# Second-layer-norm prologue: loads and statistics of tile pair 1 moved ahead of the last hop's second half (sync queue, vector engine and the two shared schedules)

A Trainium2 kernel in raw Bass, reviewed for correctness before it was run.

## The reference

~~~python
import numpy as np
import jax
import jax.numpy as jnp
def _softmax(x, axis=-1):
    return jax.nn.softmax(x, axis=axis)
def _gelu(x):
    return jax.nn.gelu(x, approximate=True)
def _silu(x):
    return jax.nn.silu(x)
def _sigmoid(x):
    return jax.nn.sigmoid(x)
def _layernorm(x, axis=-1, eps=1e-05):
    m = jnp.mean(x, axis=axis, keepdims=True)
    v = jnp.var(x, axis=axis, keepdims=True)
    return (x - m) / jnp.sqrt(v + eps)
def _scatter_add(tgt, idx, src, axis=0):
    return tgt.at[idx].add(src)
def _segment_sum(src, seg, n):
    return jax.ops.segment_sum(src, seg, n)
kernel_name = 'mk_gnn_ffn_d2_gnn_r8_7cca6f'
def setup_inputs(seed: int=0):
    np.random.seed(seed)
    _w = jnp.asarray
    def _rec_inputs():
        import jax
        import jax.numpy as jnp
        _gk = jax.random.key(seed)
        x = -0.0003747 + 1 * jax.random.normal(jax.random.fold_in(_gk, 1), (1250, 1024), jnp.float32)
        _s = jax.random.randint(jax.random.fold_in(_gk, 2), (10000,), 0, 1250, jnp.int32)
        _d = jax.random.randint(jax.random.fold_in(_gk, 3), (10000,), 0, 1250, jnp.int32)
        _loop = jnp.arange(1250, dtype=jnp.int32)
        src = jnp.concatenate([_s, _d, _loop])
        dst = jnp.concatenate([_d, _s, _loop])
        _o = jnp.argsort(dst, stable=True)
        src = src[_o]
        dst = dst[_o]
        return (x, src, dst)
    x, src, dst = _rec_inputs()
    def _L0_gnn_setup():
        import jax, jax.numpy as jnp
        import numpy as np
        N_DIAS = 64
        L = 60
        N = N_DIAS * L
        E = N_DIAS * L * (L - 1)
        D = 1024
        H = 512
        K = 4
        def _build_edges():
            idx = np.arange(L)
            src = np.repeat(idx, L)
            dst = np.tile(idx, L)
            m = src != dst
            src, dst = (src[m], dst[m])
            offs = (np.arange(N_DIAS) * L)[:, None]
            row = (src[None, :] + offs).reshape(-1)
            col = (dst[None, :] + offs).reshape(-1)
            return (row.astype(np.int32), col.astype(np.int32))
        key = jax.random.key(seed)
        k0, k1, k2 = jax.random.split(key, 3)
        row, col = _build_edges()
        return {'emotions_feat': jax.random.normal(k0, (N, D), jnp.float32), 'W1': jax.random.normal(k1, (D, H), jnp.float32) * 0.02, 'b1': jnp.zeros((H,), jnp.float32), 'Wg': jax.random.normal(k2, (K, 2 * H, 1), jnp.float32) * 0.02, 'bg': jnp.zeros((K, 1), jnp.float32), 'row': jnp.asarray(row), 'col': jnp.asarray(col)}
    _L0_gnn_all = _L0_gnn_setup()
    _L0_gnn_in = {k: v for k, v in _L0_gnn_all.items() if k in ('W1', 'b1', 'Wg', 'bg')}
    del _L0_gnn_all
    def _L0_ffn_setup():
        import jax, jax.numpy as jnp
        import numpy as np
        B, C, D, O = (4, 512, 1024, 1024)
        PROJ = 256
        RANKS = [1, 2, 4, 8]
        E = len(RANKS)
        CLAMP_MAX = float(np.log(1.0 / 0.01))
        def _l2norm(v, axis):
            return v / jnp.maximum(jnp.linalg.norm(v, axis=axis, keepdims=True), 1e-12)
        key = jax.random.key(seed)
        ks = jax.random.split(key, 16)
        inp = {'x': jax.random.normal(ks[0], (B, C, D), dtype=jnp.float32), 'W': jax.random.normal(ks[1], (O, D), dtype=jnp.float32) / np.sqrt(D), 'Wp': jax.random.normal(ks[2], (PROJ, D), dtype=jnp.float32) / np.sqrt(D), 'bp': jnp.zeros((PROJ,), dtype=jnp.float32), 'sim': jax.random.normal(ks[3], (PROJ, E), dtype=jnp.float32) * 0.01, 'temp': jnp.full((1,), np.log(1.0 / 0.5), dtype=jnp.float32)}
        for i, r in enumerate(RANKS):
            inp[f'Wd{i}'] = jax.random.normal(ks[4 + 2 * i], (r, D), dtype=jnp.float32) / r
            inp[f'Wu{i}'] = jax.random.normal(ks[5 + 2 * i], (O, r), dtype=jnp.float32) * 0.01
        return inp
    _L0_ffn_all = _L0_ffn_setup()
    _L0_ffn_in = {k: v for k, v in _L0_ffn_all.items() if k in ('W', 'Wp', 'bp', 'sim', 'temp', 'Wd0', 'Wu0', 'Wd1', 'Wu1', 'Wd2', 'Wu2', 'Wd3', 'Wu3')}
    del _L0_ffn_all
    def _L1_gnn_setup():
        import jax, jax.numpy as jnp
        import numpy as np
        N_NODES = 3125
        N_EDGES = 50000
        D = 1024
        def _sage_layer(h, edge_src, edge_dst, deg_inv, W_self, W_neigh, b):
            msg = h[edge_src]
            agg = jax.ops.segment_sum(msg, edge_dst, num_segments=h.shape[0])
            mean = agg * deg_inv[:, None]
            return h @ W_self + mean @ W_neigh + b
        key = jax.random.key(seed)
        ks = jax.random.split(key, 8)
        s = 1.0 / np.sqrt(D)
        return {'x': jax.random.normal(ks[0], (N_NODES, D), dtype=jnp.float32), 'edge_src': jax.random.randint(ks[1], (N_EDGES,), 0, N_NODES, dtype=jnp.int32), 'edge_dst': jax.random.randint(ks[2], (N_EDGES,), 0, N_NODES, dtype=jnp.int32), 'W_self0': jax.random.normal(ks[3], (D, D), dtype=jnp.float32) * s, 'W_neigh0': jax.random.normal(ks[4], (D, D), dtype=jnp.float32) * s, 'b0': jnp.zeros((D,), dtype=jnp.float32), 'W_self1': jax.random.normal(ks[5], (D, D), dtype=jnp.float32) * s, 'W_neigh1': jax.random.normal(ks[6], (D, D), dtype=jnp.float32) * s, 'b1': jnp.zeros((D,), dtype=jnp.float32)}
    _L1_gnn_all = _L1_gnn_setup()
    _L1_gnn_in = {k: v for k, v in _L1_gnn_all.items() if k in ('W_self0', 'W_neigh0', 'b0', 'W_self1', 'W_neigh1', 'b1')}
    del _L1_gnn_all
    def _L1_ffn_setup():
        import jax, jax.numpy as jnp
        import numpy as np
        DIM = 1024
        NUM_EXPERTS = 8
        HIDDEN = 512
        CAP_FACTOR = 2.0
        B, S = (4, 256)
        key = jax.random.key(seed)
        ks = jax.random.split(key, 6)
        scale_r = 1.0 / np.sqrt(DIM)
        scale_1 = 1.0 / np.sqrt(DIM)
        scale_2 = 1.0 / np.sqrt(HIDDEN)
        return {'x': jax.random.normal(ks[0], (B, S, DIM), dtype=jnp.float32), 'router_w': jax.random.uniform(ks[1], (NUM_EXPERTS, DIM), jnp.float32, -scale_r, scale_r), 'w1': jax.random.uniform(ks[2], (NUM_EXPERTS, DIM, HIDDEN), jnp.float32, -scale_1, scale_1), 'b1': jax.random.uniform(ks[3], (NUM_EXPERTS, HIDDEN), jnp.float32, -scale_1, scale_1), 'w2': jax.random.uniform(ks[4], (NUM_EXPERTS, HIDDEN, DIM), jnp.float32, -scale_2, scale_2), 'b2': jax.random.uniform(ks[5], (NUM_EXPERTS, DIM), jnp.float32, -scale_2, scale_2)}
    _L1_ffn_all = _L1_ffn_setup()
    _L1_ffn_in = {k: v for k, v in _L1_ffn_all.items() if k in ('router_w', 'w1', 'b1', 'w2', 'b2')}
    del _L1_ffn_all
    return {'x': x, 'src': src, 'dst': dst, 'L0_gnn_W1': _L0_gnn_in['W1'], 'L0_gnn_b1': _L0_gnn_in['b1'], 'L0_gnn_Wg': _L0_gnn_in['Wg'], 'L0_gnn_bg': _L0_gnn_in['bg'], 'L0_ffn_W': _L0_ffn_in['W'], 'L0_ffn_Wp': _L0_ffn_in['Wp'], 'L0_ffn_bp': _L0_ffn_in['bp'], 'L0_ffn_sim': _L0_ffn_in['sim'], 'L0_ffn_temp': _L0_ffn_in['temp'], 'L0_ffn_Wd0': _L0_ffn_in['Wd0'], 'L0_ffn_Wu0': _L0_ffn_in['Wu0'], 'L0_ffn_Wd1': _L0_ffn_in['Wd1'], 'L0_ffn_Wu1': _L0_ffn_in['Wu1'], 'L0_ffn_Wd2': _L0_ffn_in['Wd2'], 'L0_ffn_Wu2': _L0_ffn_in['Wu2'], 'L0_ffn_Wd3': _L0_ffn_in['Wd3'], 'L0_ffn_Wu3': _L0_ffn_in['Wu3'], 'L1_gnn_W_self0': _L1_gnn_in['W_self0'], 'L1_gnn_W_neigh0': _L1_gnn_in['W_neigh0'], 'L1_gnn_b0': _L1_gnn_in['b0'], 'L1_gnn_W_self1': _L1_gnn_in['W_self1'], 'L1_gnn_W_neigh1': _L1_gnn_in['W_neigh1'], 'L1_gnn_b1': _L1_gnn_in['b1'], 'L1_ffn_router_w': _L1_ffn_in['router_w'], 'L1_ffn_w1': _L1_ffn_in['w1'], 'L1_ffn_b1': _L1_ffn_in['b1'], 'L1_ffn_w2': _L1_ffn_in['w2'], 'L1_ffn_b2': _L1_ffn_in['b2']}
def reference(x, src, dst, L0_gnn_W1, L0_gnn_b1, L0_gnn_Wg, L0_gnn_bg, L0_ffn_W, L0_ffn_Wp, L0_ffn_bp, L0_ffn_sim, L0_ffn_temp, L0_ffn_Wd0, L0_ffn_Wu0, L0_ffn_Wd1, L0_ffn_Wu1, L0_ffn_Wd2, L0_ffn_Wu2, L0_ffn_Wd3, L0_ffn_Wu3, L1_gnn_W_self0, L1_gnn_W_neigh0, L1_gnn_b0, L1_gnn_W_self1, L1_gnn_W_neigh1, L1_gnn_b1, L1_ffn_router_w, L1_ffn_w1, L1_ffn_b1, L1_ffn_w2, L1_ffn_b2):
    import jax
    import jax.numpy as jnp
    def _L0_gnn_ref(emotions_feat, W1, b1, Wg, bg, row, col):
        import jax, jax.numpy as jnp
        import numpy as np
        N_DIAS = 64
        L = 60
        N = N_DIAS * L
        E = N_DIAS * L * (L - 1)
        D = 1024
        H = 512
        K = 4
        def _build_edges():
            idx = np.arange(L)
            src = np.repeat(idx, L)
            dst = np.tile(idx, L)
            m = src != dst
            src, dst = (src[m], dst[m])
            offs = (np.arange(N_DIAS) * L)[:, None]
            row = (src[None, :] + offs).reshape(-1)
            col = (dst[None, :] + offs).reshape(-1)
            return (row.astype(np.int32), col.astype(np.int32))
        n = emotions_feat.shape[0]
        x1 = emotions_feat @ W1 + b1
        h = x1.shape[1]
        deg = jax.ops.segment_sum(jnp.ones_like(col, x1.dtype), col, num_segments=n)
        dis = jnp.clip(deg, 1.0) ** (-0.5)
        norm = dis[row] * dis[col]
        gnn = x1
        for k in range(Wg.shape[0]):
            Wi, Wj = (Wg[k, :h], Wg[k, h:])
            x_i = gnn[col]
            x_j = gnn[row]
            alpha = jnp.tanh(x_i @ Wi + x_j @ Wj + bg[k])
            msg = norm[:, None] * alpha * x_j
            agg = jax.ops.segment_sum(msg, col, num_segments=n)
            gnn = gnn + agg
        return jnp.concatenate([x1, gnn], axis=1)
    def _L0_ffn_ref(x, W, Wp, bp, sim, temp, Wd0, Wu0, Wd1, Wu1, Wd2, Wu2, Wd3, Wu3):
        import jax, jax.numpy as jnp
        import numpy as np
        B, C, D, O = (4, 512, 1024, 1024)
        PROJ = 256
        RANKS = [1, 2, 4, 8]
        E = len(RANKS)
        CLAMP_MAX = float(np.log(1.0 / 0.01))
        def _l2norm(v, axis):
            return v / jnp.maximum(jnp.linalg.norm(v, axis=axis, keepdims=True), 1e-12)
        base = jnp.einsum('bcd,od->bco', x, W)
        xf = x.reshape(-1, x.shape[-1])
        proj = _l2norm(xf @ Wp.T + bp, axis=1)
        simn = _l2norm(sim, axis=0)
        scale = jnp.exp(jnp.minimum(temp, CLAMP_MAX))
        logits = proj @ simn * scale
        lw = jax.nn.softmax(logits, axis=1)
        top1 = jnp.argmax(lw, axis=1)
        ret = jnp.where(jnp.arange(E)[None, :] == top1[:, None], lw, 0.0)
        ret = ret.reshape(x.shape[0], x.shape[1], E)
        downs = (Wd0, Wd1, Wd2, Wd3)
        ups = (Wu0, Wu1, Wu2, Wu3)
        l = jnp.stack([jnp.einsum('bcr,or->bco', jnp.einsum('bcd,rd->bcr', x, d), u) for d, u in zip(downs, ups)], axis=2)
        res = jnp.sum(ret[..., None] * l, axis=2)
        return base + res
    def _L1_gnn_ref(x, edge_src, edge_dst, W_self0, W_neigh0, b0, W_self1, W_neigh1, b1):
        import jax, jax.numpy as jnp
        import numpy as np
        N_NODES = 3125
        N_EDGES = 50000
        D = 1024
        def _sage_layer(h, edge_src, edge_dst, deg_inv, W_self, W_neigh, b):
            msg = h[edge_src]
            agg = jax.ops.segment_sum(msg, edge_dst, num_segments=h.shape[0])
            mean = agg * deg_inv[:, None]
            return h @ W_self + mean @ W_neigh + b
        N = x.shape[0]
        deg = jax.ops.segment_sum(jnp.ones_like(edge_dst, dtype=x.dtype), edge_dst, num_segments=N)
        deg_inv = 1.0 / jnp.maximum(deg, 1.0)
        h = jax.nn.relu(_sage_layer(x, edge_src, edge_dst, deg_inv, W_self0, W_neigh0, b0))
        out = _sage_layer(h, edge_src, edge_dst, deg_inv, W_self1, W_neigh1, b1)
        return out
    def _L1_ffn_ref(x, router_w, w1, b1, w2, b2):
        import jax, jax.numpy as jnp
        import numpy as np
        DIM = 1024
        NUM_EXPERTS = 8
        HIDDEN = 512
        CAP_FACTOR = 2.0
        B, S = (4, 256)
        Bz, Sz, Dz = x.shape
        E = router_w.shape[0]
        capacity = max(1, int(Sz * CAP_FACTOR / E) + 1)
        scores = jax.nn.softmax(jnp.einsum('bsd,ed->bse', x, router_w), axis=-1)
        scores_t = jnp.swapaxes(scores, 1, 2)
        gate_vals, sel_idx = jax.lax.top_k(scores_t, capacity)
        b_idx = jnp.arange(Bz)[:, None, None]
        tokens = x[b_idx, sel_idx]
        h = jnp.einsum('becd,edh->bech', tokens, w1) + b1[None, :, None, :]
        h = jax.nn.gelu(h, approximate=False)
        y = jnp.einsum('bech,ehd->becd', h, w2) + b2[None, :, None, :]
        gated = y * gate_vals[..., None]
        out = jnp.zeros_like(x).at[b_idx, sel_idx].add(gated)
        return out
    x = x + _L0_gnn_ref(_layernorm(x, axis=-1), L0_gnn_W1, L0_gnn_b1, L0_gnn_Wg, L0_gnn_bg, src, dst)
    x = x + _L0_ffn_ref(_layernorm(x, axis=-1)[None], L0_ffn_W, L0_ffn_Wp, L0_ffn_bp, L0_ffn_sim, L0_ffn_temp, L0_ffn_Wd0, L0_ffn_Wu0, L0_ffn_Wd1, L0_ffn_Wu1, L0_ffn_Wd2, L0_ffn_Wu2, L0_ffn_Wd3, L0_ffn_Wu3)[0]
    x = x + _L1_gnn_ref(_layernorm(x, axis=-1), src, dst, L1_gnn_W_self0, L1_gnn_W_neigh0, L1_gnn_b0, L1_gnn_W_self1, L1_gnn_W_neigh1, L1_gnn_b1)
    x = x + _L1_ffn_ref(_layernorm(x, axis=-1)[None], L1_ffn_router_w, L1_ffn_w1, L1_ffn_b1, L1_ffn_w2, L1_ffn_b2)[0]
    return x
_drawn_inputs = setup_inputs
def setup_inputs(seed=0):
    import zlib
    import numpy as np
    out = dict(_drawn_inputs(seed))
    spreads = {'L0_gnn_b1': (0.0, 0.1),
     'L0_gnn_bg': (0.0, 0.1),
     'L0_ffn_bp': (0.0, 0.8),
     'L1_gnn_b0': (0.0, 0.1),
     'L1_gnn_b1': (0.0, 0.1)}
    factors = {'L0_ffn_Wd1': 2.735,
     'L0_ffn_Wu1': 2.868,
     'L0_ffn_Wd2': 4.062,
     'L0_ffn_Wu2': 4.25,
     'L0_ffn_Wd3': 8.0,
     'L0_ffn_Wu3': 7.979,
     'L1_ffn_b1': 56.033,
     'L1_ffn_b2': 8.0}
    for name, (base, spread) in spreads.items():
        noise = np.random.default_rng([zlib.crc32(name.encode()), seed]).standard_normal(out[name].shape)
        drawn = base * np.exp(spread * noise) if base else spread * noise
        out[name] = jnp.asarray(drawn.astype(out[name].dtype))
    for name, factor in factors.items():
        out[name] = (out[name] * factor).astype(out[name].dtype)
    return out
~~~

## The kernel before

This version passed the check below.

Parts that the change does not touch are left out, as marked.

~~~python
from contextlib import ExitStack, contextmanager
import concourse.bass as bass
from concourse import mybir
from concourse.alu_op_type import AluOpType as ALU
ACT = mybir.ActivationFunctionType
F32, F16, I32 = mybir.dt.float32, mybir.dt.float16, mybir.dt.int32
AX_X = mybir.AxisListType.X
NODES, D = 1250, 1024
NT, TP = 10, 128
NP = NT * TP
CC = 512
assert NP >= NODES + 2
P = 128
KT = D // P
H = 512
HOPS = 4
EDGES, EP = 21250, 125
NCH = EDGES // EP
assert NCH * EP == EDGES
WIN = 50
NWIN = NODES // WIN
GC = 4
PAIRS = NCH // 2
assert PAIRS * 2 == NCH
BATCHES = ((0, 2), (2, 6), (6, 10))
HALF = 5 * TP
PROJ = 256
RANKS = (1, 2, 4, 8)
NR = sum(RANKS)
NE = 8
CAP = max(1, int(NODES * 2.0 / NE) + 1)
SLOT = -(-CAP // 3)
GS = 1024.0
EPS = 1e-5
SA, SW = 16.0, 256.0
UNSCALE = 1.0 / (SA * SW)
class Steps:
    def __init__(self, eng, sem):
        self.eng, self.sem, self.at, self.local = eng, sem, 0, 0
    def link(self, ins):
        ins.then_inc(self.sem, 1)
        self.at, self.local = self.at + 1, self.local + 1
        self.eng.wait_ge(self.sem, self.at)
    @contextmanager
    def loop(self, start, end, per):
        before, outer = self.at, self.local
        with self.eng.Fori(start, end) as i:
            self.at, self.local = before + (i - start) * per, 0
            yield i
            assert self.local == per, (self.local, per)
        self.at, self.local = before + (end - start) * per, outer + (end - start) * per
def tile_of(t, i):
    if isinstance(i, int):
        return t[:, i]
    v = t[:, bass.ds(i, 1)]
    names = "abc"[: len(v.shape) - 2]
    return v.rearrange(f"p o {' '.join(names)} -> p (o {names[0]}) {' '.join(names[1:])}" if names else "p o -> p o")
STEP = 3
CUTS = 2 ** STEP - 1
BITS = 30
LINKS = 14
CW = WIN + 2
assert NT * CW < 2048 and TP == 128 and NWIN > 2 * NT
ROWS = ((0, 3), (3, 2), (5, 3), (8, 2))
LOGIT_MAX = 4.605170185988092
def staged(loop, stats, tr, ln, work, per=0):
    stats(0), ln(0, 0), ln(0, 1), tr(0, 0)
    with loop(0, NT // 2 - 1, per) as r:
        stats(r + 1), tr(r, 1), ln(r + 1, 0), work(r, 0)
        tr(r + 1, 0), ln(r + 1, 1), work(r, 1)
    tr(NT // 2 - 1, 1), work(NT // 2 - 1, 0), work(NT // 2 - 1, 1)
def staged_late(loop, stats, tr, ln, steps, per=0):
    last = NT // 2 - 1
    def work(i, j, first=False):
        for step, lag in steps:
            if lag == 0:
                step(i, j)
            elif lag == -2:
                if not (isinstance(i, int) and i == last):
                    step(i + 1, j)
            elif not first:
                step(*((i, 0) if j == 1 else (i - 1, 1)))
    stats(1), ln(1, 0), work(0, 0, True)
    with loop(0, last - 1, per) as r:
        tr(r + 1, 0), ln(r + 1, 1), work(r, 1)
        stats(r + 2), tr(r + 1, 1), ln(r + 2, 0), work(r + 1, 0)
    tr(last, 0), ln(last, 1), work(last - 1, 1)
    tr(last, 1), work(last, 0)
    work(last, 1)
    for step, lag in steps:
        if lag == 1:
            step(last, 1)
def chained(loop, steps, per=0, early=None):
    def at(i, j, t=None):
        for step, lag in steps:
            if t is None or 0 <= t - lag < NT:
                step(*((i, j) if lag == 0 else (i - 1, j) if lag == 2 else (i, 0) if j == 1 else (i - 1, 1)))
    at(0, 0, 0), at(0, 1, 1)
    if early:
        early()
    with loop(1, NT // 2, per) as r:
        at(r, 0), at(r, 1)
    at(NT // 2, 0, NT), at(NT // 2, 1, NT + 1)
def flow(loop, load, store, again):
    load(1, 0), load(1, 1), load(2, 0), store(0, 0)
    with loop(0, 2) as r:
        load(r + 2, 1), store(r, 1), again(r + 1, 0)
        load(r + 3, 0), store(r + 1, 0), again(r + 1, 1)
    load(4, 1), store(2, 1), again(3, 0)
    for i in (3, 4):
        store(i, 0), again(i, 1), store(i, 1)
        if i == 3:
            again(4, 0)
def flow_late(loop, load, store, again, ahead):
    load(1, 0), load(1, 1), load(2, 0), load(2, 1), store(0, 0)
    with loop(0, 2) as r:
        load(r + 3, 0), store(r, 1), again(r + 1, 0)
        load(r + 3, 1), store(r + 1, 0), again(r + 1, 1)
    store(2, 1), again(3, 0), store(3, 0), again(3, 1), store(3, 1), again(4, 0), ahead()
    store(4, 0), again(4, 1), store(4, 1)
def trailing(loop, work, tr, per=0):
    work(0, 0)
    with loop(0, NT // 2 - 1, per) as r:
        work(r, 1), tr(r, 0)
        work(r + 1, 0), tr(r, 1)
    work(NT // 2 - 1, 1), tr(NT // 2 - 1, 0), tr(NT // 2 - 1, 1)
def over_experts(loop, first, body, last, per=0):
    first()
    with loop(0, 2, per) as r:
        body(r, 0, 2)
        body(r, 1, 2)
    body(2, 0, 2)
    body(2, 1, 1)
    body(3, 0, 0)
    last(3, 1)
def after(i, j):
    return (i, 1) if j == 0 else (i + 1, 0)
def none(*_):
    pass
def build(nc, a):
    with ExitStack() as ctx:
        group = [ctx]
        def sb(name, shape, dt):
            return group[-1].enter_context(nc.sbuf_tensor(name, shape, dt))
        def sem(name):
            return ctx.enter_context(nc.semaphore(name))
        def sem2(name):
            return [sem(f"{name}{j}") for j in range(2)]
        def dram(name, shape, dt):
            return nc.dram_tensor(name, shape, dt).ap()
        x1_d = dram("x1_d", (NP, H), F32)
        xg_d = dram("xg_d", (NP, H), F32)
        out_d = nc.dram_tensor("out", (NP, D), F32, kind="ExternalOutput").ap()
        x2_d = dram("x2_d", (NP, D), F32)
        self_d = dram("self_d", (NP, D), F32)
        h_d = dram("h_d", (NP, 2 * D), F16)
        ps = ctx.enter_context(nc.psum_tensor("ps", [P, 8, 512], F32))
        def bank16(b):
            return ps[:, b, :].bitcast(F16)
# ... lines 160 to 269 left out
        WPN = KT * (PROJ + NR)
# ... lines 271 to 323 left out
        cy = sb("cy", [TP, 1, D], F32)
        cx = sb("cx", [P, 2, D], F32)
        gC.close()
        group.pop()
# ... lines 328 to 354 left out
        class LN:
            def __init__(self, n, dmas=1, x=0, stats=0, ln=0, turns=0):
                self.dmas = dmas
                self.x0, self.r, self.n, self.m = x, stats, ln, turns
                self.mm, self.out = sem(f"s_{n}_mm"), sem(f"s_{n}_out")
                self.x = ln_x
# ... lines 361 to 363 left out
        A, B = LN("A"), LN("B", 2, 1, nb, NT, NT)
        C = LN("C", 1, 1 + NT, nb + NT // 2, 2 * NT, 2 * NT)
        D_ = LN("D", 1, 1 + 3 * NT // 2, nb + NT, 3 * NT, 4 * NT)
        s_B_res, s_B_st = sem2("s_B_res"), sem2("s_B_st")
        N = [LN(f"N{l}", turns=3 * NT) for l in range(2)]
# ... lines 369 to 392 left out
        s_th, s_hm, s_hhi, s_hlo, s_half, s_gev, s_pmm, s_ghi = (
            sem("s_" + n) for n in ("th", "hm", "hhi", "hlo", "half", "gev", "pmm", "ghi"))
        s_gn, s_xg, s_xgl = sem("s_gn"), sem2("s_xg"), sem2("s_xgl")
        s_tick = sem("s_tick")
        def rows(ap, t, n=1):
# ... lines 398 to 463 left out
        def _(g):
# ... lines 465 to 513 left out
            def convert(src, n, width, hi, lo, done, buf):
                def load(c, j):
                    g.dma_start(buf[:, j, 0:width], src(c)).then_inc(s_stage[j], 16)
                def split(c, j, u):
# ... lines 518 to 524 left out
                u0 = list(uses)
                load(0, 0), load(1, 1)
                with step.loop(0, n // 2 - 1, 6) as r:
                    for j in range(2):
                        split(2 * r + j, j, r + 1 + u0[j])
                        load(2 * r + 2 + j, j)
                for j in range(2):
                    split(n - 2 + j, j, n // 2 + u0[j])
# ... lines 533 to 565 left out
            for j in range(2):
                g.wait_ge(s_xg[j], 16 * (NT // 2))
            whole(a["ws0"], wb, s_ws0, stage_b)
            g.wait_ge(B.mm, NT)
# ... lines 570 to 602 left out
            def body(i, j, more):
                if more:
                    gather(i + 1, j)
                scatter(i, j)
            for j in range(2):
                g.wait_ge(s_h[j], 16 * (NT // 2))
                g.wait_ge(s_N_st[j], 16 * (NT // 2))
            over_experts(lambda a_, b_, _: g.Fori(a_, b_), lambda: (gather(0, 0), gather(0, 1)), body, scatter)
        @block.sync
        def _(sp):
            sp.dma_start(dst_i[:], a["dstT"]).then_inc(s_edges, 16)
            sp.dma_start(src_i[:], a["srcT"]).then_inc(s_edges, 16)
            sp.dma_start(rng_i[:], a["dstR"].rearrange("p (h n) -> p h n", h=2)).then_inc(s_edges, 16)
            for t, s in ((b1, a["b1"].partition_broadcast(TP)), (b1col, a["b1col"]), (bg, a["bg"].partition_broadcast(TP)),
                         (wg, a["wg"].rearrange("(k p) n -> p k n", p=P))):
                sp.dma_start(t[:], s).then_inc(s_small, 16)
            def load_x(n, done):
                t0, t1 = BATCHES[n]
                sp.dma_start(xt[:, t0:t1, :], a["x"][t0 * TP:t1 * TP].rearrange("(t p) n -> p t n", p=TP)).then_inc(done, 16)
            w1_src = a["W1"].rearrange("(c k p) n -> c p k n", p=P, k=2)
            def load_w1(c):
                sp.dma_start(stage[:, c % 2].rearrange("p (k n) -> p k n", k=2), w1_src[c]).then_inc(s_w1f[c % 2], 16)
            load_x(0, A.x[0])
            sp.dma_start(w1t, a["W1T"].rearrange("(k p) n -> p k n", p=P)).then_inc(s_w1t, 16)
            load_w1(0), load_w1(1), load_x(1, A.x[1])
            for c in range(2, 4):
                sp.wait_ge(s_w1, c - 1)
                load_w1(c)
            sp.wait_ge(s_w1t, 16)
            load_x(2, s_w1t)
            with sp.Fori(0, NT // 2) as r:
                for j in range(2):
                    sp.wait_ge(s_A_add, 2 * r + j + 1)
                    sp.dma_start(rows(x1_d, 2 * r + j), tile_of(xt, 2 * r + j)[:, 0:H]).then_inc(s_A_st[j], 16)
            for j in range(2):
                sp.wait_ge(s_A_st[j], 16 * (NT // 2))
            sp.wait_ge(s_half, 10 * (HOPS - 1) + 5)
            for h in range(2):
                sp.dma_start(xh[h], five(a["x"][:, H:D], h)).then_inc(s_xgl[h], 16)
            def load_part(src, t, j, half, dst, done):
                sp.dma_start(dst[0:TP, j, half * H:(half + 1) * H], rows(src, t)).then_inc(done[j], 16)
            def load_x1(t, j, dst, done):
                load_part(x1_d, t, j, 0, dst, done)
                load_part(xg_d, t, j, 1, dst, done)
            def store_xg(t):
                sp.wait_ge(s_gev, 10 * (HOPS - 1) + t + 6)
                sp.dma_start(rows(xg_d, t), gn[:, t, :]).then_inc(s_xg[t % 2], 16)
            sp.wait_ge(s_hlo, 2 * NT * HOPS + 2)
            for part in range(3):
                sp.dma_start(wu[part * NR:(part + 1) * NR, :], a["wu"]).then_inc(s_bc, 16)
            for j in range(2):
                load_part(x1_d, j, j, 0, cx, B.x)
            sp.wait_ge(s_gn, 1)
            for t, s_ in ((simn[:].rearrange("p e n -> p (e n)"), a["simT"].partition_broadcast(TP)),
                          (bp[:], a["bp"].partition_broadcast(TP)), (sml[:, 40:41], a["temp"].partition_broadcast(TP))):
                sp.dma_start(t, s_).then_inc(s_bc, 16)
            store_xg(0), store_xg(1)
            for j in range(2):
                sp.wait_ge(s_xg[j], 16)
                load_part(xg_d, j, j, 1, cx, B.x)
            sp.wait_ge(s_half, 10 * HOPS)
            sp.dma_start(wpf, a["wpd"].rearrange("(k p) n -> p k n", p=P)).then_inc(s_wpf, 16)
            for t in range(2, NT):
                store_xg(t)
            for j in range(2):
                sp.wait_ge(s_xg[j], 16 * (NT // 2))
            sp.wait_ge(s_half, 10 * HOPS + 5)
            for j in range(2):
                load_x1(j, j, cr, s_B_res)
            def load_b(i, j):
                sp.wait_ge(B.y, B.n + 2 * i + j - 1)
                load_x1(2 * i + j, j, cx, B.x)
            def store_b(i, j):
                sp.wait_ge(B.out, 2 * i + j + 3)
                sp.dma_start(rows(x2_d, 2 * i + j), cr[:, j, :]).then_inc(s_B_st[j], 16)
            def ahead_b():
                sp.dma_start(bias[:], a["bs0"].partition_broadcast(TP)).then_inc(s_bias0, 16)
                for j in range(2):
                    sp.wait_ge(B.y, B.n + NT - 1 + j)
                    sp.wait_ge(s_B_st[j], 16)
                    sp.dma_start(cx[0:TP, j, :], rows(x2_d, j)).then_inc(C.x[j], 16)
            def again_b(i, j):
                sp.wait_ge(s_B_st[j], 16 * i)
                load_x1(2 * i + j, j, cr, s_B_res)
            flow_late(sp.Fori, load_b, store_b, again_b, ahead_b)
            for j in range(2):
                sp.wait_ge(s_B_st[j], 16 * (NT // 2))
            def load_c(i, j):
                sp.wait_ge(C.y, C.n + 2 * i + j - 1)
                sp.dma_start(cx[0:TP, j, :], rows(x2_d, 2 * i + j)).then_inc(C.x[j], 16)
            def store_self(S, i, j):
                sp.wait_ge(S.out, 2 * i + j + 3)
                sp.dma_start(rows(self_d, 2 * i + j), cr[:, j, :]).then_inc(s_S_st[j], 16)
            def again_c(i, j):
                sp.wait_ge(s_S_st[j], 16 * i)
                sp.sem_inc(s_saved, 1)
            flow(sp.Fori, load_c, lambda i, j: store_self(C, i, j), again_c)
            for j in range(2):
                sp.wait_ge(s_S_st[j], 16 * (NT // 2))
            sp.dma_start(bias[:], a["bs1"].partition_broadcast(TP)).then_inc(s_bias1, 16)
            for j in range(2):
                sp.dma_start(cr[:, j, :], rows(self_d, j)).then_inc(s_N_res[0][j], 16)
            with sp.Fori(0, NT // 2 - 1) as r:
                for j in range(2):
                    sp.wait_ge(N[0].out, 2 * r + j + 3)
                    sp.dma_start(cr[:, j, :], rows(self_d, 2 * r + 2 + j)).then_inc(s_N_res[0][j], 16)
            for j in range(2):
                sp.wait_ge(N[0].out, NT + 1 + j)
                sp.dma_start(cr[:, j, :], rows(x2_d, j)).then_inc(s_S_res[j], 16)
            def again_s(i, j):
                sp.wait_ge(s_S_st[j], 16 * (NT // 2 + i))
                sp.dma_start(cr[:, j, :], rows(x2_d, 2 * i + j)).then_inc(s_S_res[j], 16)
            flow(sp.Fori, none, lambda i, j: store_self(S1, i, j), again_s)
            for j in range(2):
                sp.wait_ge(s_S_st[j], 16 * NT)
                sp.dma_start(cr[:, j, :], rows(self_d, j)).then_inc(s_N_res[1][j], 16)
# ... lines 719 to 770 left out
        def _(pe):
# ... lines 772 to 784 left out
            pe.wait_ge(s_rmin, 1)
            pe.matmul(ps[0:1, 4, 384:384 + P], rmin[:, 0:1], ident[:], start=True, stop=True).then_inc(s_row, 1)
            pe.wait_ge(s_w1, 4)
            pe.wait_ge(s_v1, 1)
            def products(t):
# ... lines 790 to 793 left out
                for k in range(KT):
                    for part, ws in ((0, (0, 1)), (1, (0,))):
# ... lines 796 to 800 left out
                        ins = pe.matmul(ps[:, 4, 16 * t:16 * t + width], lhs, v1s[:, k, 0:width], start=(k == 0 and part == 0),
                                        stop=(k == KT - 1), skip_group_check=True)
                ins.then_inc(A.mm, 1)
            def turn_a(t):
# ... lines 805 to 808 left out
            def window(w):
# ... lines 810 to 818 left out
                for c in range(GC):
                    ins = pe.matmul(acc, oh_s[:, j, c, :], oh_d[:, j, c, :], start=(c == 0), stop=False, skip_group_check=True)
                ins.then_inc(s_gfree, 1)
                with pe.Fori(0, visits):
# ... lines 823 to 827 left out
                    for c in range(GC):
                        ins = pe.matmul(acc, tile_of(oh_s[:, 2:4, c, :], n % 2), tile_of(oh_d[:, 2:4, c, :], n % 2),
                                        start=False, stop=False, skip_group_check=True)
                    ins.then_inc(s_xfree, 1)
                    pe.reg_add(count, count, 1)
                pe.matmul(acc, zero16[:, 0:P], zero16[:], start=False, stop=True, skip_group_check=True).then_inc(s_win, 1)
            turn_a(0)
            for t in range(NT):
# ... lines 836 to 852 left out
            def broadcast_a(banks=(5, 6, 7)):
                for t in range(NT):
                    ins = pe.matmul(ps[0:TP, banks[t // 4], (t % 4) * TP:(t % 4 + 1) * TP],
                                    acur[:, t:t + 1].to_broadcast([TP, TP]), ident[0:TP, 0:TP], start=True, stop=True)
                ins.then_inc(s_a, 1)
            def tile_hop(k, h, g, d, ring):
                if g == 0:
                    pe.wait_ge(s_gev, 10 * k + 5 * h + d + 1)
                for s_ in range(5 * g, 5 * g + 5):
                    wh, wl = (tile_of(hopd[:, h, part, s_, :, :], d) for part in range(2))
                    gh, gl = (tile_of(gp2[:, part], ring * NT + s_) for part in range(2))
                    acc = ps[:, d, :] if isinstance(d, int) else ps[:, bass.ds(d, 1), :].rearrange("p o n -> p (o n)")
                    pe.matmul(acc, wh, gh, start=(s_ == 0), stop=False, skip_group_check=True)
                    pe.matmul(acc, wh, gl, start=False, stop=False, skip_group_check=True)
                    ins = pe.matmul(acc, wl, gh, start=False, stop=(s_ == NT - 1), skip_group_check=True)
                if g == 1:
                    ins.then_inc(s_half, 1)
# ... lines 870 to 878 left out
            def chain():
                for s_ in range(NT):
                    for part, w_ in ((0, 32), (1, 8)):
                        for strip, (t0, n) in enumerate(ROWS):
                            ins = pe.matmul(ps[32 * strip:32 * strip + w_, 5, 0:n * P], pp[:, s_, 0:w_],
                                            hopd[:, t0 // 5, part, s_, t0 % 5:t0 % 5 + n, :], start=(s_ == 0 and part == 0),
                                            stop=(s_ == NT - 1), skip_group_check=True, tile_position=(0, 32 * strip))
                            if s_ == NT - 1 and part == 1:
                                ins.then_inc(s_pmm, 1)
# ... lines 888 to 899 left out
            with pe.Fori(0, HOPS - 1) as k:
# ... lines 901 to 907 left out
                for t in range(3):
                    ins = pe.matmul(ps[0:TP, 6, 32 * t:32 * t + 32], prow[:, t * P:t * P + TP],
                                    sel[:].rearrange("p q n -> p (q n)"), start=True, stop=True)
                ins.then_inc(s_cols, 1)
                with pe.Fori(1, 3) as d:
# ... lines 913 to 933 left out
            tile_hop(last, 1, 1, 4, ring)
            def wide(lhs, w, b, last=True):
                for k in range(KT):
                    for part, ws in ((0, (0, 1)), (1, (0,))):
# ... lines 938 to 967 left out
            def up(i, j):
# ... lines 969 to 971 left out
                for c in range(2):
                    ins = pe.matmul(ps[:, 2 + 2 * j + c, :], zT[:], wus[:, c * 512:(c + 1) * 512], start=False, stop=True)
                ins.then_inc(B.mm, 1)
            staged_late(lambda a_, b_, _: pe.Fori(a_, b_), none,
# ... lines 976 to 1017 left out
            def route(i, j):
# ... lines 1019 to 1021 left out
                for k in range(KT):
                    pe.matmul(ps[:, 6 + j, 0:16], dyT[:, j, 0, k, :], rws[:, k, :], start=(k == 0), stop=(k == KT - 1),
                              skip_group_check=True)
                    ins = pe.matmul(ps[:, 6 + j, 0:8], dyT[:, j, 1, k, :], rws[:, k, 0:8], start=False, stop=(k == KT - 1),
                                    skip_group_check=True)
                ins.then_inc(D_.mm, 1)
            pe.wait_ge(s_rw, 1)
# ... lines 1029 to 1039 left out
            W2 = 2 * NE
            pe.matmul(ps[0:TP, 7, 0:NT * W2], tri16[:, 0:TP], marks_flat, start=True, stop=False, skip_group_check=True)
            for d in range(1, NT):
                pe.matmul(ps[0:TP, 7, d * W2:NT * W2], ones16[0:TP, 0:TP], marks_flat[:, 0:(NT - d) * W2],
                          start=False, stop=False, skip_group_check=True)
            equal = ps[0:TP, 7, 0:NT * W2].rearrange("p (t k n) -> p t k n", k=2, n=NE)[:, :, 1, :]
            for t in range(NT):
                ins = pe.matmul(equal, ones16[0:TP, 0:TP], marks[:, t, 0, :].unsqueeze(1).to_broadcast([TP, NT, NE]),
                                start=False, stop=(t == NT - 1), skip_group_check=True)
            ins.then_inc(s_cnt, 1)
            def lists(i, j):
# ... lines 1051 to 1112 left out
        def _(s):
# ... lines 1114 to 1118 left out
            s.wait_ge(s_const, 1)
            def ln(t):
                j = t % 2
                s.wait_ge(A.aff, 1 + sum(t >= t1 for _, t1 in BATCHES))
# ... lines 1123 to 1162 left out
            def window_out(w):
                s.wait_ge(s_win, w + 1)
                s.activation(adj[:, :, w * WIN:(w + 1) * WIN],
                             ps[0:TP, 5 + w % 3, 0:NT * WIN].rearrange("p (t n) -> p t n", n=WIN), ACT.Copy).then_inc(s_winev, 1)
            ln(0), ln(1), turned(0), sources(0), sources(1)
            for t in range(NT):
                if t + 1 < NT:
                    turned(t + 1)
                if t + 2 < NT:
                    ln(t + 2)
                window_out(2 * t), sources(2 * t + 2), window_out(2 * t + 1), sources(2 * t + 3)
            def copy_arow(k, banks=(5, 6, 7)):
# ... lines 1175 to 1226 left out
            def ln_b(i, j):
                ln_scalar(s, B, i, j, cx[0:TP], cy, byh[:, j, :])
            def copy16(o, x_):
                return s.activation(o, x_, ACT.Copy)
# ... lines 1231 to 1249 left out
            staged(lambda a_, b_, _: s.Fori(a_, b_),
                   none, lambda i, j: to_tb(C, i, j),
                   lambda i, j: ln_scalar(s, C, i, j, cx[0:TP], cy, tile_of(nm[:, 0], 2 * i + j)), none)
            def means(l):
                for c in range(3):
                    nt = min(4, NT - 4 * c)
                    with s.Fori(0, KT // 2) as r:
                        for j in range(2):
                            f = 2 * r + j
                            s.wait_ge(s_M_m, KT * (3 * l + c) + f + 3)
                            s.activation(tile_of(tb[:, 0, :, 4 * c:4 * c + nt, :], f)[:, :, 0:TP],
                                         cx[:, j, 0:nt * TP].rearrange("p (t n) -> p t n", n=TP), ACT.Copy).then_inc(s_M_hi, 1)
            def relu(i, j):
                t = 2 * i + j
                s.wait_ge(N[0].out, t + 3)
                s.activation(cx[0:TP, j, :], cx[0:TP, j, :], ACT.Relu, scale=SA).then_inc(s_N_relu, 1)
                s.wait_ge(s_N_relu, t + 1)
                s.activation(tile_of(nm[:, 0], t), cx[0:TP, j, :], ACT.Copy).then_inc(N[0].hi, 1)
            means(0)
            trailing(lambda a_, b_, _: s.Fori(a_, b_), relu, lambda i, j: to_tb(N[0], i, j))
# ... lines 1270 to 1280 left out
            chained(lambda a_, b_, _: s.Fori(a_, b_), [
                (lambda i, j: ln_scalar(s, D_, i, j, cr, cy, dyh[:, j, 0, :], h_stored, each=True), 0),
                (lambda i, j: evacuate(s, copy16, D_, i, j, 0, dyT[:, j, 0, :, 0:TP]), 1), (route, 2)], early=first_high)
            def high(i, j, m):
# ... lines 1285 to 1322 left out
        def _(v):
# ... lines 1324 to 1353 left out
            def ranges():
# ... lines 1355 to 1365 left out
                v.sem_inc(s_lohi, 1)
            def stats(n, loaded):
                t0, t1 = BATCHES[n]
                v.wait_ge(loaded, 32 if n == 2 else 16)
# ... lines 1370 to 1409 left out
            def one_hots(w):
# ... lines 1411 to 1422 left out
                with v.Fori(0, visits):
# ... lines 1424 to 1428 left out
                    v.reg_add(at_chunk, at_chunk, GC)
            edges(), stats(0, A.x[0])
            for c in range(4):
                w1_low(c)
            split_v1(), ranges()
            v.wait_ge(s_small, 64)
            turned(0), one_hots(0), stats(1, A.x[1]), one_hots(1)
            for t in range(NT):
                if t + 1 < NT:
# ... lines 1438 to 1442 left out
                if t == 1:
                    stats(2, s_w1t)
                one_hots(2 * t + 3)
            for w in range(2 * NT + 2, NWIN):
# ... lines 1447 to 1462 left out
            def hop_half(k, h):
                with v.Fori(0, NT // 2) as r:
# ... lines 1465 to 1471 left out
                    for j in range(2):
                        n = NT * (2 * k + h) + 2 * r + j
                        v.wait_ge(s_hhi, n + 3)
                        v.tensor_tensor(tile_of(hop[:, h, 1], 2 * r + j).rearrange("p (d n) -> p d n", n=P)[:, :, 0:TP],
                                        hm[:, j, :].rearrange("p (d n) -> p d n", n=TP),
                                        tile_of(hop[:, h, 0], 2 * r + j).rearrange("p (d n) -> p d n", n=P)[:, :, 0:TP],
                                        ALU.subtract).then_inc(s_hlo, 1)
            def new_features(k, h, ring, split=True):
                for d in range(5):
                    t = 5 * h + d
# ... lines 1482 to 1523 left out
            def up_weights():
                v.memset(zT[:], 0.0)
                v.memset(zcat[:], 0.0)
                link(v.memset(wus[:], 0.0))
                v.wait_ge(s_bc, 96)
                NW = 3 * NR
                v.tensor_scalar(masku[:, 2:3], pidx[0:48, :], float(NR), None, ALU.is_ge)
                link(v.tensor_scalar(masku[:, 3:4], pidx[0:48, :], float(2 * NR), None, ALU.is_lt))
                link(v.tensor_tensor(masku[:, 0:1], masku[:, 2:3], masku[:, 3:4], ALU.mult))
                v.tensor_scalar(masku[:, 1:2], masku[:, 0:1], -1.0, 1.0, ALU.mult, ALU.add)
                link(v.tensor_scalar(wu[0:NW, :], wu[0:NW, :], SW, None, ALU.mult))
                link(v.tensor_copy(wus[0:NW, :], wu[0:NW, :]))
                link(v.tensor_tensor(wul[0:NW, :], wu[0:NW, :], wus[0:NW, :], ALU.subtract))
                link(v.tensor_scalar(wul[0:NW, :], wul[0:NW, :], masku[0:NW, 0:1], None, ALU.mult))
                link(v.scalar_tensor_tensor(wus[0:NW, :], wus[0:NW, :], masku[0:NW, 1:2], wul[0:NW, :], ALU.mult, ALU.add))
                v.sem_inc(s_bcc, 1)
            def likeness():
                for e in range(4):
                    link(v.tensor_tensor_reduce(junk[:], simn[:, e, :], simn[:, e, :], 1.0, 0.0, ALU.mult, ALU.add, sml[:, e:e + 1]))
                link(v.tensor_scalar(sml[:, 8:9], sml[:, 40:41], LOGIT_MAX, None, ALU.min))
                v.sem_inc(s_ss, 1)
            def likeness_scaled():
                v.wait_ge(s_nrm, 1)
                link(v.tensor_scalar(sml[:, 4:8], sml[:, 4:8], 1e-12, None, ALU.max))
                link(v.reciprocal(sml[:, 20:24], sml[:, 4:8]))
                link(v.tensor_scalar(sml[:, 24:28], sml[:, 20:24], sml[:, 9:10], None, ALU.mult))
                for e in range(4):
                    ins = v.tensor_scalar(simn[:, e, :], simn[:, e, :], sml[:, 24 + e:25 + e], None, ALU.mult)
                    v.memset(first4[:, e:e + 1], float(4 - e))
                link(ins)
            def low_b(i, j):
                ln_low(v, B, i, j, cy, byh[:, j, :], byl[:, j, :])
            def tr_b(i, j, bank=0):
                evacuate(v, v.tensor_copy, B, i, j, 1, btT[:, j, 1, :, 0:TP], bank)
            def stats_b(i):
                ln_stats(v, step, B, i, cx[0:TP])
            v.wait_ge(s_gev, 10 * (HOPS - 1) + 5)
            add_rest(0)
            v.wait_ge(s_gn, 1)
            new_features(HOPS - 1, 0, 0, False)
            up_weights()
            stats_b(0), add_rest(1), likeness()
            low_b(0, 0), low_b(0, 1)
            v.wait_ge(s_wp, 1)
            v.scalar_tensor_tensor(wp[:, 1], wpf, SW, wp[:, 0], ALU.mult, ALU.subtract).then_inc(s_wp, 1)
            likeness_scaled()
            tr_b(0, 0, 6), tr_b(0, 1, 6)
            v.wait_ge(s_gn, 2)
            new_features(HOPS - 1, 1, 0, False)
            v.sem_inc(B.out, 2), v.sem_inc(s_pjf, 1)
            def col(n):
                return sml[:, n:n + 1]
            def gate_b(i, j):
                t = 2 * i + j
                v.wait_ge(s_pj, t + 1)
                link(v.scalar_tensor_tensor(q[:], ps[0:TP, 6, 0:PROJ], UNSCALE, bp[:], ALU.mult, ALU.add))
                link(v.tensor_scalar(zr[:, 0, 0:NR], ps[0:TP, 6, PROJ:PROJ + NR], UNSCALE, None, ALU.mult))
                v.sem_inc(s_pjf, 1)
                link(v.tensor_tensor_reduce(junk[:], q[:], q[:], 1.0, 0.0, ALU.mult, ALU.add, col(10)))
                v.sem_inc(s_ss, 1)
                for e in range(4):
                    link(v.tensor_tensor_reduce(junk[:], q[:], simn[:, e, :], 1.0, 0.0, ALU.mult, ALU.add, sm4[:, 0, e:e + 1]))
            def gate_b2(i, j):
                t = 2 * i + j
                v.wait_ge(s_nrm, t + 2)
                link(v.tensor_scalar(col(12), col(11), 1e-12, None, ALU.max))
                link(v.reciprocal(col(13), col(12)))
                link(v.tensor_scalar(sm4[:, 1, :], sm4[:, 0, :], col(13), None, ALU.mult))
                link(v.tensor_reduce(col(14), sm4[:, 1, :], AX_X, ALU.max))
                link(v.tensor_scalar(col(15), col(14), -1.0, None, ALU.mult))
                v.sem_inc(s_lg, 1)
            def gate_b3(i, j):
                t = 2 * i + j
                v.wait_ge(s_ex, t + 1)
                link(v.tensor_reduce(col(16), sm4[:, 2, :], AX_X, ALU.add))
                link(v.reciprocal(col(17), col(16)))
                link(v.tensor_scalar(sm4[:, 3, :], sm4[:, 2, :], col(17), None, ALU.mult))
                link(v.tensor_reduce(col(18), sm4[:, 3, :], AX_X, ALU.max))
                link(v.scalar_tensor_tensor(sm4[:, 4, :], sm4[:, 3, :], col(18), first4[:], ALU.is_ge, ALU.mult))
                link(v.tensor_reduce(col(19), sm4[:, 4, :], AX_X, ALU.max))
                link(v.scalar_tensor_tensor(sm4[:, 5, :], sm4[:, 4, :], col(19), sm4[:, 3, :], ALU.is_equal, ALU.mult))
                at = 0
                for e, rank in enumerate(RANKS):
                    ins = v.tensor_scalar(zr[:, 1, at:at + rank], zr[:, 0, at:at + rank], sm4[:, 5, e:e + 1], SA,
                                          ALU.mult, ALU.mult)
                    at += rank
                link(ins)
                v.tensor_copy(zcat[:, j, NR:2 * NR], zr[:, 1, 0:NR])
                link(v.tensor_copy(zcat[:, j, 0:NR], zr[:, 1, 0:NR]))
                v.tensor_tensor(zcat[:, j, 2 * NR:3 * NR], zr[:, 1, 0:NR], zcat[:, j, 0:NR], ALU.subtract).then_inc(s_zc, 1)
            def copy_down(i, j):
                t = 2 * i + j
# ... lines 1616 to 1626 left out
            def low_later(i, j):
                if not (isinstance(i, int) and (i, j) == (1, 0)):
                    low_b(i, j)
            staged_late(step.loop, stats_b,
                        tr_b, lambda i, j: low_b(i, j) if isinstance(i, int) and (i, j) == (1, 0) else None,
                        [(gate_b, 0), (low_later, -2), (gate_b2, 0), (copy_down, 1), (gate_b3, 0), (out_b, 1)], LINKS + 44)
# ... lines 1633 to 1635 left out
            def own(S, i, j, x_there):
# ... lines 1637 to 1650 left out
                v.sem_inc(S.out, 1)
            staged(step.loop, lambda i: ln_stats(v, step, C, i, cx[0:TP]), lambda i, j: to_tb(C, i, j),
                   lambda i, j: ln_low(v, C, i, j, cy, tile_of(nm[:, 0], 2 * i + j), tile_of(nm[:, 1], 2 * i + j)),
                   lambda i, j: own(C, i, j, False), LINKS + 2)
            def means(l):
                for c in range(3):
                    nt = min(4, NT - 4 * c)
                    w_ = nt * TP
                    with v.Fori(0, KT // 2) as r:
                        for j in range(2):
# ... lines 1661 to 1663 left out
                            v.wait_ge(s_M_lo, n + 1)
                            v.tensor_tensor(cx[:, j, 0:w_], ps[:, 6 + j, 0:w_], dinv_row[:, CC * c:CC * c + w_],
                                            ALU.mult).then_inc(s_M_m, 1)
                        for j in range(2):
                            n = KT * (3 * l + c) + 2 * r + j
                            v.wait_ge(s_M_hi, n + 3)
                            v.tensor_tensor(tile_of(tb[:, 1, :, 4 * c:4 * c + nt, :], 2 * r + j)[:, :, 0:TP],
                                            cx[:, j, 0:w_].rearrange("p (t n) -> p t n", n=TP),
                                            tile_of(tb[:, 0, :, 4 * c:4 * c + nt, :], 2 * r + j)[:, :, 0:TP],
                                            ALU.subtract).then_inc(s_M_lo, 1)
            v.sem_inc(s_M_m, 2), v.sem_inc(s_M_hi, 2), v.sem_inc(s_M_lo, 2)
            means(0)
            def hidden(i, j):
# ... lines 1677 to 1679 left out
                for c in range(2):
                    cc = slice(c * 512, (c + 1) * 512)
                    ins = v.scalar_tensor_tensor(cx[0:TP, j, cc], ps[0:TP, 2 + 2 * j + c, :], UNSCALE, cr[:, j, cc],
                                                 ALU.mult, ALU.add)
                link(ins)
                v.sem_inc(N[0].out, 1)
                v.wait_ge(N[0].hi, N[0].m + t + 1)
                v.tensor_tensor(tile_of(nm[:, 1], t), cx[0:TP, j, :], tile_of(nm[:, 0], t), ALU.subtract).then_inc(N[0].lo, 1)
            v.sem_inc(N[0].out, 2)
            trailing(step.loop, hidden, lambda i, j: to_tb(N[0], i, j), 2)
            v.sem_inc(S1.out, 2)
            v.wait_ge(s_bias1, 16)
            with step.loop(0, NT // 2, 4) as r:
                own(S1, r, 0, True)
                own(S1, r, 1, True)
            means(1)
            v.sem_inc(N[1].out, 2)
# ... lines 1697 to 1837 left out
def kernel(**inputs):
# ... lines 1839 to 1863 left out
    aps = {n: nc.dram_tensor("in_" + n, x.shape, mybir.dt.from_np(x.dtype), kind="ExternalInput").ap()
# ... lines 1865 to 1869 left out
~~~

## The change

The change fills time in which the vector engine waits for the second half of the last graph hop. As soon as tiles 2 and 3 of the graph output are in DRAM, the sync queue reloads them into `cx`, instead of first storing all ten tiles. The vector engine then computes their layer-norm statistics before it evacuates tiles 5 to 9. `staged_late` and `flow_late` lose the steps that are now issued earlier, so each load and each statistics pass still happens once.

~~~diff
--- before.py
+++ after.py
@@ -79,9 +79,9 @@
                 if not (isinstance(i, int) and i == last):
                     step(i + 1, j)
             elif not first:
                 step(*((i, 0) if j == 1 else (i - 1, 1)))
-    stats(1), ln(1, 0), work(0, 0, True)
+    ln(1, 0), work(0, 0, True)
     with loop(0, last - 1, per) as r:
         tr(r + 1, 0), ln(r + 1, 1), work(r, 1)
         stats(r + 2), tr(r + 1, 1), ln(r + 2, 0), work(r + 1, 0)
     tr(last, 0), ln(last, 1), work(last - 1, 1)
@@ -111,9 +111,9 @@
         store(i, 0), again(i, 1), store(i, 1)
         if i == 3:
             again(4, 0)
 def flow_late(loop, load, store, again, ahead):
-    load(1, 0), load(1, 1), load(2, 0), load(2, 1), store(0, 0)
+    load(2, 0), load(2, 1), store(0, 0)
     with loop(0, 2) as r:
         load(r + 3, 0), store(r, 1), again(r + 1, 0)
         load(r + 3, 1), store(r + 1, 0), again(r + 1, 1)
     store(2, 1), again(3, 0), store(3, 0), again(3, 1), store(3, 1), again(4, 0), ahead()
@@ -643,8 +643,11 @@
                 sp.dma_start(dst[0:TP, j, half * H:(half + 1) * H], rows(src, t)).then_inc(done[j], 16)
             def load_x1(t, j, dst, done):
                 load_part(x1_d, t, j, 0, dst, done)
                 load_part(xg_d, t, j, 1, dst, done)
+            def load_b(i, j):
+                sp.wait_ge(B.y, B.n + 2 * i + j - 1)
+                load_x1(2 * i + j, j, cx, B.x)
             def store_xg(t):
                 sp.wait_ge(s_gev, 10 * (HOPS - 1) + t + 6)
                 sp.dma_start(rows(xg_d, t), gn[:, t, :]).then_inc(s_xg[t % 2], 16)
             sp.wait_ge(s_hlo, 2 * NT * HOPS + 2)
@@ -661,18 +664,20 @@
                 sp.wait_ge(s_xg[j], 16)
                 load_part(xg_d, j, j, 1, cx, B.x)
             sp.wait_ge(s_half, 10 * HOPS)
             sp.dma_start(wpf, a["wpd"].rearrange("(k p) n -> p k n", p=P)).then_inc(s_wpf, 16)
-            for t in range(2, NT):
+            for t in range(2, 5):
+                store_xg(t)
+            for j in range(2):
+                sp.wait_ge(s_xg[j], 32)
+                load_b(1, j)
+            for t in range(5, NT):
                 store_xg(t)
             for j in range(2):
                 sp.wait_ge(s_xg[j], 16 * (NT // 2))
             sp.wait_ge(s_half, 10 * HOPS + 5)
             for j in range(2):
                 load_x1(j, j, cr, s_B_res)
-            def load_b(i, j):
-                sp.wait_ge(B.y, B.n + 2 * i + j - 1)
-                load_x1(2 * i + j, j, cx, B.x)
             def store_b(i, j):
                 sp.wait_ge(B.out, 2 * i + j + 3)
                 sp.dma_start(rows(x2_d, 2 * i + j), cr[:, j, :]).then_inc(s_B_st[j], 16)
             def ahead_b():
@@ -1567,8 +1572,9 @@
             v.wait_ge(s_wp, 1)
             v.scalar_tensor_tensor(wp[:, 1], wpf, SW, wp[:, 0], ALU.mult, ALU.subtract).then_inc(s_wp, 1)
             likeness_scaled()
             tr_b(0, 0, 6), tr_b(0, 1, 6)
+            stats_b(1)
             v.wait_ge(s_gn, 2)
             new_features(HOPS - 1, 1, 0, False)
             v.sem_inc(B.out, 2), v.sem_inc(s_pjf, 1)
             def col(n):
~~~

## The check

The check is the build for the chip, then a run in the instruction-level simulator with its race detector on. The run must end, and the outputs must be finite and agree with the reference within bounds. The ways it can end:

A. it passes
B. a data race: two accesses to the same memory (SBUF, PSUM or DRAM) that nothing orders, a PSUM bank conflict among them
C. a semaphore race: a wait that different increments can meet, or an increment or clear that is not ordered with a wait and can change what the wait sees
D. deadlock or hang: instructions wait on each other for ever, whether the build finds the cycle, the simulator stops, or the run times out
E. NaN or inf turns up in an output or on the way
F. wrong values: finite, but they differ from the reference by more than the check allows
G. a read of memory that was never written or still holds another tile's data, or an access out of bounds
H. the build refuses the kernel: no space, an operand or instruction that the hardware rules do not allow, or a check of the builder such as low-precision accumulation
I. the chip stops the program with an error

## The review, before the run

**Semaphore `s_xg`, the place that deserves the least trust.** `store_xg(t)` posts 16 on `s_xg[t % 2]`.
- Before the new block, tiles 0 and 1 are stored and waited for with `sp.wait_ge(s_xg[j], 16)`, so both counters are known to be 16.
- `for t in range(2, 5): store_xg(t)` then issues tiles 2 and 4 on `s_xg[0]` and tile 3 on `s_xg[1]`.
- The next wait is `sp.wait_ge(s_xg[j], 32)`. For `j = 1`, exactly 32 has been issued, so the wait means that tile 3 has landed.
- For `j = 0`, 48 has been issued. Tile 2 or tile 4 can lift the count from 16 to 32, and so can eight engine completions from each.

Nothing orders the two stores. Tile 4 waits only on `s_gev >= 40`, which counts vector evacuations and says nothing about the store of tile 2. Both leave from SP, but the Trainium skill (DMA: Bandwidth & Descriptors) states that completion is not FIFO per issuing engine. It also says that two DMAs in flight on one semaphore can satisfy a wait meant for the first.

`load_b(1, 0)` then reads `xg_d` rows of tile 2 on the strength of that wait. Its other wait, on `B.y`, concerns only the normalisation of tile 0.

The rest of the shown code avoids this shape. `sp.wait_ge(s_w1t, 16)` stands before `load_x(2, s_w1t)`. `again_b` waits for everything issued so far on its parity. The old code issued no further store on the same `s_xg` semaphore between the store of tile 0 or 1 and its wait, and ended on the full 80. Stopping the first loop at tile 3, or waiting for 48 on `s_xg[0]`, would have kept the rule.

**Data race on `xg_d`.** The same gap leaves the write of tile 2 and the read in `load_b(1, 0)` formally unordered. In a run where stores finish in issue order the values come out right. The wait comes before the read, so a detector should name the ambiguous wait first.

**Deadlock.** `stats_b(1)` now precedes `new_features(HOPS - 1, 1, ...)`, so its inputs must not depend on that call.
- Stores 2 to 4 need `s_gev` of 38, 39 and 40, which the first-half `new_features` supplies.
- `load_b(1, j)` needs `B.y >= B.n + 1` and `B.n + 2`, the normalisation of tiles 0 and 1. The vector engine has already passed `low_b(0, 1)` and `tr_b(0, 1, 6)`, which consume those results.
- Stores 5 to 9 now sit behind the loads on sync, but nothing before `stats_b(1)` needs them. No cycle found.

**Buffer `cx`.** Tiles 2 and 3 overwrite the bytes of tiles 0 and 1. The `B.y` wait inside `load_b` covers the scalar reads, and the statistics of pair 0 come before those. Safe.

**Counts on `B.x`.** Each tile still posts two DMAs per parity, and the next pair is gated by `B.y`. Pair 1 is issued once, since `flow_late` now starts at `load(2, 0)`. Safe.

**`x1_d` reads.** All its stores were waited for through `s_A_st` long before. Safe.

**Schedules.** PE passes `none` as `stats`, and the scalar side appears to do the same, so dropping `stats(1)` changes only the vector engine. `stats_b(1)` lies outside any `step.loop`, so the `LINKS + 44` assertion is unaffected. Safe.

**PSUM.** Statistics read SBUF only. Banks 0 to 4 and bank 6 keep their users. Safe.

**Shapes, dtypes, numerics.** No expression changes, only its place in the order. `load_b` is defined before its new use. Safe.

**Uninitialised reads.** Reading `xg_d` tile 2 before its store lands is unlikely in the simulator, with tile 2 stored first and equal sizes.

Chances: A 0.18, B 0.09, C 0.66, D 0.03, E 0.01, F 0.01, G 0.01, H 0.01, I 0.00.

Forecast: C.

## The result

The version failed with a semaphore race.

~~~text
SemaphoreRace: SP (I-1209) waits for semaphore $251 s_xg0 >= 32, which can be met by SP (I-1203) (incremented it to 32) and also by SP (I-1207) (incremented it to 48): on hardware the wait may pass after either.
~~~

## The repair

A later version passed the same check. Against the failing version:

~~~diff
--- before.py
+++ after.py
@@ -659,24 +659,24 @@
             for t, s_ in ((simn[:].rearrange("p e n -> p (e n)"), a["simT"].partition_broadcast(TP)),
                           (bp[:], a["bp"].partition_broadcast(TP)), (sml[:, 40:41], a["temp"].partition_broadcast(TP))):
                 sp.dma_start(t, s_).then_inc(s_bc, 16)
             store_xg(0), store_xg(1)
             for j in range(2):
                 sp.wait_ge(s_xg[j], 16)
                 load_part(xg_d, j, j, 1, cx, B.x)
             sp.wait_ge(s_half, 10 * HOPS)
             sp.dma_start(wpf, a["wpd"].rearrange("(k p) n -> p k n", p=P)).then_inc(s_wpf, 16)
-            for t in range(2, 5):
+            for t in range(2, 4):
                 store_xg(t)
             for j in range(2):
                 sp.wait_ge(s_xg[j], 32)
                 load_b(1, j)
-            for t in range(5, NT):
+            for t in range(4, NT):
                 store_xg(t)
             for j in range(2):
                 sp.wait_ge(s_xg[j], 16 * (NT // 2))
             sp.wait_ge(s_half, 10 * HOPS + 5)
             for j in range(2):
                 load_x1(j, j, cr, s_B_res)
             def store_b(i, j):
                 sp.wait_ge(B.out, 2 * i + j + 3)
                 sp.dma_start(rows(x2_d, 2 * i + j), cr[:, j, :]).then_inc(s_B_st[j], 16)
~~~

## Which parts matter

Each of these was run through the same check:

- only the part of the repair at lines 668 to 668 (from `for t in range(2, 5):`) of the failing version: deadlocked ("DeadlockException: Deadlock detected! / simulate(): machine quiescent with 42 timeline(s) still parked — deadlock: /   core 0 I-1226: parked on SemWait { wait: SyncWait { sync_type: semaphore, id: 251, ant_name: Some("s_xg0"), wait_mode: sem_ge_imm, wait_value: Some(80), wait_reg: None }, receive_overhead_ns: 0 }")
- only the part of the repair at lines 673 to 673 (from `for t in range(5, NT):`) of the failing version: failed with a semaphore race, as before

## Why

The fault is the upper bound of the first of the two loops into which the old store loop was split, together with the wait after it:

- `for t in range(2, 5):` with `store_xg(t)`
- `sp.wait_ge(s_xg[j], 32)` followed by `load_b(1, j)`

`store_xg(t)` posts 16 on `s_xg[t % 2]`. Counted out for the even semaphore, tile 0 brings it to 16, and SP has waited for that value earlier. Tile 2 brings it to 32 and tile 4 to 48. The odd semaphore gets tile 1 (16) and tile 3 (32) by the same point.

When SP reaches the wait for `s_xg[0] >= 32`, the stores of tiles 2 and 4 have both been issued. No wait between them asks that the store of tile 2 has landed. `store_xg(4)` waits only for `s_gev` to reach 40, a count of vector evacuations. Either store's 16 can therefore be the one that lifts the count from 16 to 32.

The message says exactly this. I-1203 "incremented it to 32", which by the count is the store of tile 2. I-1207 "incremented it to 48", which is the store of tile 4. The wait I-1209 may pass after either. What the wait is there to protect is `load_b(1, 0)`, which reads tile 2 back from `xg_d`.

On the odd semaphore the value 32 equals everything issued so far, so that wait has one meaning. The message does not name it.

The repair changes two lines.

- **`for t in range(2, 4):`** removes the race. Only tiles 0 to 3 are stored before the waits, so 32 is all that has been issued on each semaphore and can only mean that the tile has landed. This is a cure: the wait now proves that the `xg_d` rows the load reads have landed.
- **`for t in range(4, NT):`** keeps tile 4 stored exactly once. It does not touch the race.

The part runs show the division.

With only the first line changed, tile 4 is in neither loop. `s_xg[0]` then receives tiles 0, 2, 6 and 8, which is 64. In code order, SP runs the loop over tiles 5 to 9 and then waits for `16 * (NT // 2)`, which is 80. The store that would supply the last 16 appears nowhere, so no instruction holds the key. The printed deadlock is a wait on `s_xg0` for 80. It does not name the engine, and the GpSimd code has a wait for the same value.

With only the second line changed, tile 4 is stored in both loops. The first of these stores still precedes the wait for 32, and the race is reported as before.

The rest of the change is present in the version that passes and has nothing to do with the fault: the shortened openings of `staged_late` and `flow_late`, the earlier definition of `load_b`, and the earlier `stats_b(1)`.

Keeping tile 4 in the first loop and waiting for 48 on `s_xg[0]` would also ask for everything issued (not run).

The evidence does not settle whether any run would have read stale rows of tile 2, or whether the checker would have reported a data race on `xg_d` as well. The failing run's report names only the semaphore.

## On a chip

Yes, it can do harm: engine completions of tile 4's store can fill the count to 32 while part of tile 2's store is still in flight, and `load_b(1, 0)` could then bring stale `xg_d` rows into `cx` and spoil that tile's values. This rests on the Trainium skill (DMA: Bandwidth & Descriptors), which says that DMAs in flight on one semaphore can satisfy a wait early and reports stale data observed on trn2. How often the timing would expose it in this kernel is not shown.

## The review in hindsight

The review was right, in both the letter and the place. The deciding step was to compare the wait value with everything issued on each semaphore by that point: "For `j = 0`, 48 has been issued", against 32 on the odd one. It then asked whether anything made tile 4's store wait for tile 2's, and found that `s_gev >= 40` counts evacuations only.

It also predicted that the semaphore check would speak before any data race, and a semaphore race is what was reported.

The suggested fix is right about the race and leaves one thing unsaid. "Stopping the first loop at tile 3" is half of the repair. Taken alone it drops the store of tile 4, and the run of that single line deadlocked on the wait for 80. The second loop's start has to move with it.

## What to carry to other kernels

When a loop of DMAs is split so that a consumer can start early, list for each semaphore all that has been issued before the new wait and compare that sum with the wait value. If more has been issued than the wait asks for, a later DMA can meet it in place of the one that matters, unless another wait already orders the two. With a semaphore indexed by parity, count each parity separately, since an odd number of items loads the two unequally. When a split point moves, move both bounds together, because a dropped item starves the later full-count wait.
